# A change to a kernel

A Trainium2 kernel in Tile for eight cores. Each change is traced through the code before it is run; then its result is given, and at the end why.

## The inputs

From the reference program:

~~~python
kernel_name = 'mk_decoder_preln_d1_seqx_r4_97a3f2'
~~~

The reference program's inputs, by name, type and shape, before any split over the cores:

~~~text
x: bfloat16 [32, 112, 256]
ctx_1024: bfloat16 [32, 375, 256]
L0_attn_wq: bfloat16 [256, 8, 128]
L0_attn_wk: bfloat16 [256, 8, 128]
L0_attn_wv: bfloat16 [256, 8, 128]
L0_attn_wo: bfloat16 [8, 128, 256]
L0_ffn_w1: bfloat16 [1024, 256]
L0_ffn_b1: bfloat16 [1024]
L0_ffn_w2: bfloat16 [256, 1024]
L0_ffn_b2: bfloat16 [256]
~~~

## The kernel

This version passes the check below.

~~~python
import ml_dtypes
import numpy as np
import concourse.bass as bass
from concourse import mybir
BF = mybir.dt.bfloat16
F16 = mybir.dt.float16
F32 = mybir.dt.float32
I32 = mybir.dt.int32
ACT = mybir.ActivationFunctionType
ALU = mybir.AluOpType
AX = mybir.AxisListType
PSUM = bass.MemoryType.PSUM
NB, T, M, H, D, S2, F = 4, 112, 256, 8, 128, 375, 1024
G1 = 2.0 * 0.7978845608028654
G2 = 0.7978845608028654 * 0.044715
def input_shard_spec():
    return {
        "x": (("core_a", "core_b", "hbm"), None, None),
        "ctx_1024": (("core_a", "core_b", "hbm"), None, None),
    }
def _consts():
    parts, at = {}, 0
    pos = np.arange(T, dtype=np.float64)
    fr = 2500.0 ** (-np.arange(64, dtype=np.float64) / 64)
    rad = (pos[None, :] * fr[:, None]).astype(np.float32)
    cos = np.tile(np.cos(rad), (2, 1))
    sin = np.tile(np.sin(rad), (2, 1))
    parts["cos"] = cos
    parts["sin"] = np.concatenate([sin, -sin], axis=1)
    parts["eye"] = np.eye(128, dtype=np.float32)
    i = np.arange(128)
    m = np.where(i[None, :T] > i[:, None], np.float32(-1e30), np.float32(0))
    parts["mask"] = np.tile(m, (1, 4))
    mt = np.where(i[:, None] > i[None, :T], np.float32(-1e30), np.float32(0))
    parts["maskT"] = np.tile(mt, (1, 4))
    blk = np.zeros((128, 2), np.float32)
    blk[:64, 0] = 1
    blk[64:, 1] = 1
    parts["blk"] = blk
    bs = np.zeros((128, 4, T), np.float32)
    for c in range(4):
        bs[c, c] = 1
    bs[4] = 1
    parts["bsel"] = bs.reshape(128, -1)
    sel = np.zeros((128, 8, 128), np.float32)
    for k in range(16):
        sel[k, k // 2, (k % 2) * 64:(k % 2) * 64 + 64] = 1
    parts["sel"] = sel.reshape(128, -1)
    parts["ones"] = np.ones((128, 128), np.float32)
    where = {}
    for k, v in parts.items():
        where[k] = (at, v.shape[1])
        at += v.shape[1]
    return np.concatenate(list(parts.values()), axis=1).astype(ml_dtypes.bfloat16), where
def kernel(tc, ins, outs):
    nc = tc.nc
    out = outs[0]
    table, where = _consts()
    ctab = nc.inline_tensor(table)
    with (
        tc.tile_pool(name="cst", bufs=1) as cst,
        tc.tile_pool(name="wk", bufs=2) as wk,
        tc.tile_pool(name="ps", bufs=1, space=PSUM) as ps,
    ):
        x = cst.tile([T, NB, M], BF, name="x")
        nc.sync.dma_start(out=x[:], in_=ins["x"].rearrange("b t m -> t b m"))
        ct = cst.tile([128, table.shape[1]], BF, name="ct")
        nc.scalar.dma_start(out=ct[:], in_=ctab[:, :])
        wq = cst.tile([128, 2, H, D], BF, name="wq")
        wkk = cst.tile([128, 2, H, D], BF, name="wkk")
        wv = cst.tile([128, 2, H * D], BF, name="wv")
        nc.sync.dma_start(out=wq[:], in_=ins["L0_attn_wq"].rearrange("(c p) h d -> p c h d", c=2))
        nc.sync.dma_start(out=wkk[:], in_=ins["L0_attn_wk"].rearrange("(c p) h d -> p c h d", c=2))
        nc.sync.dma_start(out=wv[:], in_=ins["L0_attn_wv"].rearrange("(c p) h d -> p c (h d)", c=2))
        wqp = cst.tile([128, 2, 2, H, 64], BF, name="wqp")
        wkp = cst.tile([128, 2, 2, H, 64], BF, name="wkp")
        for d, w in ((wqp, wq), (wkp, wkk)):
            for e in range(2):
                nc.vector.tensor_copy(d[:, :, e], w[:, :, :, e * 64:(e + 1) * 64])
        cx = cst.tile([125, NB, 3, M], BF, name="cx")
        nc.sync.dma_start(out=cx[:], in_=ins["ctx_1024"].rearrange("b (c p) m -> p b c m", p=125))
        wo = cst.tile([128, H, M], BF, name="wo")
        nc.sync.dma_start(out=wo[:], in_=ins["L0_attn_wo"].rearrange("h d m -> d h m"))
        w1 = cst.tile([128, 8, M], BF, name="w1")
        nc.sync.dma_start(out=w1[:], in_=ins["L0_ffn_w1"].rearrange("(c p) i -> p c i", p=128))
        w2 = cst.tile([128, 2, F], BF, name="w2")
        nc.sync.dma_start(out=w2[:], in_=ins["L0_ffn_w2"].rearrange("(c p) f -> p c f", p=128))
        b1 = cst.tile([4, 2, 128], BF, name="b1")
        nc.sync.dma_start(out=b1[:], in_=ins["L0_ffn_b1"].rearrange("(g c p) -> c g p", g=2, c=4))
        b2 = cst.tile([1, M], BF, name="b2")
        nc.sync.dma_start(out=b2[:], in_=ins["L0_ffn_b2"].rearrange("(o m) -> o m", o=1))
        def C(name, rows=128):
            a, w = where[name]
            return ct[0:rows, a:a + w]
        eye = C("eye")
        eyeT = eye[0:T, 0:T]
        cosb = C("cos").unsqueeze(1).broadcast_to([128, 8, T])
        sinb = C("sin").rearrange("p (e t) -> p e t", e=2).unsqueeze(1).broadcast_to([128, 4, 2, T])
        mask, maskT = C("mask", T), C("maskT", T)
        blk, bsel, ones = C("blk"), C("bsel", 5), C("ones")
        sel = C("sel").rearrange("p (k m) -> p k m", k=8)
        rTs = [cst.tile([128, T], BF, name="rT%d" % i) for i in range(2)]
        for r in rTs:
            nc.gpsimd.memset(r[:], 0.0)
        nhalf = cst.tile([128, 1], F32, name="nhalf")
        nc.vector.memset(nhalf[:], -0.5)
        def bank(tag, shape, dt=F32, bufs=1):
            return ps.tile(shape, dt, tag=tag, bufs=bufs, name="p_" + tag)
        mm = nc.tensor.matmul
        def quant(dst, src, shape, back, tag):
            a = wk.tile(shape, BF, tag=tag + "a", bufs=1, name="qa_" + tag)
            nc.vector.tensor_scalar(a[:], src, -2.0, 127.0 / 64, ALU.max, ALU.min)
            f = wk.tile(shape, F16, tag=tag + "f", bufs=1, name="qf_" + tag)
            nc.vector.tensor_scalar(f[:], a[:], 64.0, 1536.0, ALU.mult, ALU.add)
            nc.vector.tensor_scalar(dst, f[:], 1536.0, back, ALU.subtract, ALU.mult)
        w1T = cst.tile([128, 2, F], BF, name="w1T")
        w2T = cst.tile([128, 8, M], BF, name="w2T")
        b1r = cst.tile([5, 2, 128], BF, name="b1r")
        corr = cst.tile([1, 2, M], BF, name="corr")
        def prep_ffn():
            w1q = cst.tile([128, 8, M], BF, name="w1q")
            quant(w1q[:], w1[:], [128, 8, M], 1.0 / 64, "w")
            w2q = cst.tile([128, 2, F], BF, name="w2q")
            quant(w2q[:], w2[:], [128, 2, F], 1.0 / 64, "w")
            for ic in range(2):
                p = bank("mx", [128, 8, 128], BF, 3)
                for c in range(8):
                    nc.tensor.transpose(p[:, c, :], w1q[:, c, ic * 128:(ic + 1) * 128], eye)
                nc.scalar.copy(w1T[:, ic, :], p[:].rearrange("p c f -> p (c f)"))
            for g in range(2):
                p = bank("mx", [128, 4, 2, 128], BF, 3)
                for c in range(4):
                    for oc in range(2):
                        f0 = (g * 4 + c) * 128
                        nc.tensor.transpose(p[:, c, oc, :], w2q[:, oc, f0:f0 + 128], eye)
                nc.scalar.copy(w2T[:, g * 4:(g + 1) * 4, :], p[:].rearrange("p c o f -> p c (o f)"))
            nc.vector.memset(b1r[:], 128.0)
            quant(b1r[0:4], b1[:], [4, 2, 128], 0.25, "b1")
            b2q = wk.tile([1, M], BF, bufs=1, name="b2q")
            quant(b2q[:], b2[:], [1, M], 0.25, "b2")
            n128 = cst.tile([128, 1], BF, name="n128")
            nc.vector.memset(n128[:], -128.0)
            p = bank("mx", [1, M], F32, 3)
            for c in range(8):
                mm(p[:], n128[:], w2T[:, c, :], start=(c == 0), stop=False)
            mm(p[:], ones[0:1, 0:1], b2q[:], start=False, stop=True)
            nc.scalar.copy(corr[:, 0, :], p[:])
            nc.vector.tensor_tensor(corr[:, 1, :], p[:], corr[:, 0, :], ALU.subtract)
        mv1 = cst.tile([T, NB, 2], F32, name="mv1")
        xT = cst.tile([128, NB, 2, T], BF, name="xT")
        def transpose_x(dst, src):
            p = bank("mx", [128, 2, T], BF, 3)
            for c in range(2):
                nc.tensor.transpose(p[:, c, :], src[:, c * 128:(c + 1) * 128], eyeT)
            nc.scalar.copy(dst, p[:])
        def ln1(b):
            st = wk.tile([T, 6], F32, tag="st", name="st")
            nc.vector.bn_stats(st[:], x[:, b, :])
            nc.vector.bn_aggr(mv1[:, b, :], st[:])
            xc = wk.tile([T, M], BF, tag="xc", name="xc")
            nc.vector.tensor_scalar(xc[:], x[:, b, :], mv1[:, b, 0:1], None, ALU.subtract)
            transpose_x(xT[:, b], xc)
        def ln_stats(xin):
            st = wk.tile([T, 6], F32, tag="st", name="st")
            nc.vector.bn_stats(st[:], xin)
            mv = wk.tile([T, 2], F32, tag="mv", bufs=4, name="mv")
            nc.vector.bn_aggr(mv[:], st[:])
            ve = wk.tile([T, 1], F32, tag="ve", bufs=4, name="ve")
            nc.vector.tensor_scalar(ve[:], mv[:, 1:2], 1e-5, None, ALU.add)
            rs = wk.tile([T, 1], F32, tag="rs", bufs=4, name="rs")
            nc.gpsimd.tensor_tensor(rs[:], ve[:], nhalf[0:T], ALU.pow)
            return mv, rs
        def qk_project(b, w, name):
            eo = wk.tile([128, 4, 2, T], BF, tag="eo" + name, name="eo" + name)
            sq = wk.tile([128, 4, 2, T], BF, tag="sq" + name, name="sq" + name)
            for u in range(2):
                p = bank("pj", [128, 2, 2, T], F32, 2)
                for pp in range(2):
                    pr = u * 2 + pp
                    for e in range(2):
                        for c in range(2):
                            mm(p[:, pp, e, :], w[:, c, e, 2 * pr:2 * pr + 2, :].rearrange("p h d -> p (h d)"), xT[:, b, c, :],
                               start=(c == 0), stop=(c == 1))
                nc.scalar.copy(eo[:, u * 2:u * 2 + 2], p[:])
                nc.scalar.square(sq[:, u * 2:u * 2 + 2], p[:])
            return eo, sq
        def attn(b):
            eq, sqq = qk_project(b, wqp, "q")
            ek, sqk = qk_project(b, wkp, "k")
            V = wk.tile([T, H, D], BF, tag="V", name="V")
            ss = bank("sm", [T, 2, H], F32, 1)
            for n, s in enumerate((sqq, sqk)):
                for pr in range(4):
                    for e in range(2):
                        mm(ss[:, n, 2 * pr:2 * pr + 2], s[:, pr, e, :], blk, start=(e == 0), stop=(e == 1))
            xs = wk.tile([T, 17], F32, tag="xs", name="xs")
            ep = wk.tile([T, 1], F32, tag="ep", name="ep")
            nc.vector.tensor_scalar(xs[:, 16:17], mv1[:, b, 1:2], 1e-5, None, ALU.add)
            nc.vector.tensor_scalar(ep[:], xs[:, 16:17], 128e-6, None, ALU.mult)
            nc.vector.tensor_scalar(xs[:, 0:16], ss[:].rearrange("p a h -> p (a h)"), ep[:], None, ALU.add)
            y = wk.tile([T, 17], F32, tag="y", name="y")
            t = wk.tile([T, 17], F32, tag="t", name="t")
            nc.vector.tensor_scalar(y[:].bitcast(I32), xs[:].bitcast(I32), 1, None, ALU.logical_shift_right)
            nc.vector.tensor_scalar(y[:].bitcast(I32), y[:].bitcast(I32), -1.0, float(0x5F3759DF), ALU.mult, ALU.add)
            rb = wk.tile([T, 16], BF, tag="rb", name="rb")
            for it in range(2):
                nc.vector.tensor_tensor(t[:], y[:], y[:], ALU.mult)
                nc.vector.scalar_tensor_tensor(t[:], t[:], -0.5, xs[:], ALU.mult, ALU.mult)
                if it == 0:
                    nc.vector.scalar_tensor_tensor(y[:], t[:], 1.5, y[:], ALU.add, ALU.mult)
                else:
                    y2 = wk.tile([T, 17], F32, tag="y2", name="y2")
                    nc.vector.scalar_tensor_tensor(y2[:], t[:], 1.5, y[:], ALU.add, ALU.mult)
                    nc.vector.scalar_tensor_tensor(rb[:], t[:, 0:16], 1.5, y[:, 0:16], ALU.add, ALU.mult)
            for hf in range(2):
                p = bank("pj", [T, 512], F32, 2)
                for c in range(2):
                    mm(p[:], xT[:, b, c, :], wv[:, c, hf * 512:(hf + 1) * 512], start=(c == 0), stop=(c == 1))
                nc.scalar.activation(V[:].rearrange("p h d -> p (h d)")[:, hf * 512:(hf + 1) * 512], p[:],
                                     ACT.Copy, scale=y2[:, 16:17])
            rot = []
            p = bank("mx", [16, T], BF, 3)
            nc.tensor.transpose(p[:], rb[:], eyeT)
            rT = rTs[b % 2]
            nc.scalar.copy(rT[0:16], p[:])
            for n, e0 in enumerate((eq, ek)):
                p = bank("mx", [128, 4, T], F32, 3)
                for pr in range(4):
                    mm(p[:, pr, :], sel[:, n * 4 + pr, :], rT[:], start=True, stop=True)
                rr = wk.tile([128, 4, T], BF, tag="rr%d" % n, name="rr")
                nc.scalar.copy(rr[:], p[:])
                A = wk.tile([128, 4, 2, T], BF, tag="A%d" % n, name="A")
                B = wk.tile([128, 4, 2, T], BF, tag="B%d" % n, name="B")
                R = wk.tile([128, 4, 2, T], BF, tag="R%d" % n, name="R")
                nc.vector.tensor_tensor(A[:].rearrange("p a e t -> p (a e) t"),
                                        e0[:].rearrange("p a e t -> p (a e) t"), cosb, ALU.mult)
                nc.vector.tensor_tensor(B[:], e0[:], sinb, ALU.mult)
                nc.vector.tensor_tensor(A[:], A[:], B[:, :, ::-1, :], ALU.add)
                nc.vector.tensor_tensor(R[:], A[:], rr[:].unsqueeze(2).broadcast_to([128, 4, 2, T]), ALU.mult)
                rot.append(R)
            Q, K = rot
            nm = wk.tile([T, 2, 4], BF, tag="nm", name="nm")
            for par in range(2):
                p = bank("s", [T, 4, T], F32, 2)
                r0 = par * 64
                mm(p[:].rearrange("p a t -> p (a t)"), eyeT, mask, start=True, stop=False)
                for pr in range(4):
                    for e in range(2):
                        mm(p[:, pr, :], Q[r0:r0 + 64, pr, e, :], K[r0:r0 + 64, pr, e, :], start=False,
                           stop=(pr == 3 and e == 1))
                nc.vector.tensor_reduce(nm[:, par, :], p[:], AX.X, ALU.max, negate=True)
            PT = wk.tile([T, 2, 4, T], BF, tag="PT", name="PT")
            for par in range(2):
                p = bank("s", [T, 4, T], F32, 2)
                r0 = par * 64
                mm(p[:].rearrange("p a t -> p (a t)"), eyeT, maskT, start=True, stop=False)
                for pr in range(4):
                    mm(p[:, pr, :], nm[:, par, pr:pr + 1].broadcast_to([T, T]), eyeT, start=False, stop=False)
                for pr in range(4):
                    for e in range(2):
                        mm(p[:, pr, :], K[r0:r0 + 64, pr, e, :], Q[r0:r0 + 64, pr, e, :], start=False,
                           stop=(pr == 3 and e == 1))
                nc.scalar.activation(PT[:, par], p[:], ACT.Exp)
            O = wk.tile([T, H, D], BF, tag="O", name="O")
            sm = bank("sm", [T, H], F32, 1)
            for h in range(H):
                mm(sm[:, h:h + 1], PT[:, h % 2, h // 2, :], ones[0:T, 0:1], start=True, stop=True)
            ri = wk.tile([T, H], F32, tag="ri", name="ri")
            nc.vector.reciprocal(ri[:], sm[:])
            for hf in range(2):
                p = bank("mx", [T, 4, D], F32, 3)
                for k in range(4):
                    h = hf * 4 + k
                    mm(p[:, k, :], PT[:, h % 2, h // 2, :], V[:, h, :], start=True, stop=True)
                nc.vector.tensor_tensor(O[:, hf * 4:hf * 4 + 4, :], p[:],
                                        ri[:, hf * 4:hf * 4 + 4].unsqueeze(2).broadcast_to([T, 4, D]), ALU.mult)
            p = bank("mx", [128, H, T], BF, 3)
            for h in range(H):
                nc.tensor.transpose(p[:, h, :], O[:, h, :], eyeT)
            OT = wk.tile([128, H, T], BF, tag="OT", name="OT")
            nc.scalar.copy(OT[:], p[:])
            p = bank("mx", [T, M], F32, 3)
            for h in range(H):
                mm(p[:], OT[:, h, :], wo[:, h, :], start=(h == 0), stop=(h == H - 1))
            x1 = wk.tile([T, M], F32, tag="x1", name="x1")
            nc.vector.tensor_tensor(x1[:], p[:], x[:, b, :], ALU.add)
            return x1
        def ctx_T(b):
            p = bank("mx", [128, 2, 3, 128], BF, 3)
            for hc in range(2):
                for c in range(3):
                    nc.tensor.transpose(p[:, hc, c, 0:125], cx[:, b, c, hc * 128:(hc + 1) * 128],
                                        eye[0:125, 0:125])
            t = cst.tile([128, 2, 3, 125], BF, name="cT%d" % b)
            nc.scalar.copy(t[:], p[:, :, :, 0:125])
            return t
        def xattn(b, x1, cT):
            mv, rs = ln_stats(x1[:])
            xn = wk.tile([T, M], BF, tag="xn", name="xn")
            nc.vector.tensor_scalar(xn[:], x1[:], mv[:, 0:1], rs[:], ALU.subtract, ALU.mult)
            xnT = wk.tile([128, 2, T], BF, tag="xnT", name="xnT")
            transpose_x(xnT[:], xn)
            p = bank("mx", [125, 3, T], F32, 3)
            for c in range(3):
                for hc in range(2):
                    mm(p[:, c, :], cT[:, hc, c, :], xnT[:, hc, :], start=(hc == 0), stop=(hc == 1))
            h2 = wk.tile([125, 3, T], BF, tag="h2", name="h2")
            nc.scalar.square(h2[:], p[:])
            nc.vector.tensor_scalar(h2[:], h2[:], G2, G1 / 2, ALU.mult, ALU.add)
            z = wk.tile([125, 3, T], BF, tag="z", name="z")
            nc.vector.tensor_tensor(z[:], p[:], h2[:], ALU.mult)
            th = wk.tile([125, 3, T], BF, tag="th", name="th")
            nc.scalar.activation(th[:], z[:], ACT.Tanh)
            g = wk.tile([125, 3, T], BF, tag="g", name="g")
            nc.vector.scalar_tensor_tensor(g[:], th[:], 1.0, p[:], ALU.add, ALU.mult)
            p2 = bank("mx", [T, M], F32, 3)
            for c in range(3):
                mm(p2[:], g[:, c, :], cx[:, b, c, :], start=(c == 0), stop=(c == 2))
            x2 = wk.tile([T, M], F32, tag="x2", name="x2")
            nc.vector.scalar_tensor_tensor(x2[:], p2[:], 0.5, x1[:], ALU.mult, ALU.add)
            return x2
        def ffn(b, x2, mine):
            mv, rs = ln_stats(x2[:])
            rs16 = wk.tile([T, 1], F32, tag="rs16", name="rs16")
            nc.vector.tensor_scalar(rs16[:], rs[:], 16.0, None, ALU.mult)
            xf = wk.tile([T, M], F32, tag="xf", name="xf")
            nc.vector.tensor_scalar(xf[:], x2[:], mv[:, 0:1], rs16[:], ALU.subtract, ALU.mult)
            xr = wk.tile([T, M], BF, tag="xr", name="xr")
            nc.vector.tensor_scalar(xr[:], xf[:], 12582912.0, 12582912.0, ALU.add, ALU.subtract)
            nc.vector.tensor_scalar(xr[:], xr[:], -128.0, 127.0, ALU.max, ALU.min)
            xqT = wk.tile([128, 2, T], BF, tag="xqT", name="xqT")
            transpose_x(xqT[:], xr)
            hq = wk.tile([128, 8, T], BF, tag="hq", name="hq")
            for g in range(2):
                p = bank("mx", [128, 4, T], F32, 3)
                mm(p[:].rearrange("p c t -> p (c t)"), b1r[:, g, :], bsel, start=True, stop=False)
                for c in range(4):
                    for ic in range(2):
                        f0 = (g * 4 + c) * 128
                        mm(p[:, c, :], w1T[:, ic, f0:f0 + 128], xqT[:, ic, :], start=False, stop=(c == 3 and ic == 1))
                nc.vector.tensor_scalar(hq[:, g * 4:g * 4 + 4, :], p[:], 128.0, 255.0, ALU.max, ALU.min)
            p = bank("mx", [T, M], F32, 3)
            for k in range(2):
                mm(p[:], ones[0:1, 0:T], corr[:, k, :], start=(k == 0), stop=False)
            for c in range(8):
                mm(p[:], hq[:, c, :], w2T[:, c, :], start=False, stop=(c == 7))
            nc.vector.scalar_tensor_tensor(mine, p[:], 1.0 / 16, x2[:], ALU.mult, ALU.add)
        for b in range(NB):
            ln1(b)
        mine = [cst.tile([T, M], BF, name="mine%d" % b) for b in range(NB)]
        every = [cst.tile([T, 8, M], BF, name="every%d" % b) for b in range(NB)]
        cTs = []
        for b in range(NB):
            x1 = attn(b)
            cT = ctx_T(b)
            if b == 0:
                prep_ffn()
            x2 = xattn(b, x1, cT)
            ffn(b, x2, mine[b][:])
        with tc.collective(replica_groups=[list(range(8))], shared_outs=[e[:] for e in every], sems=NB) as cc:
            for b in range(NB):
                inc = cc.remote_dma_broadcast_einops(every[b][:], mine[b][:], remote_sem=cc.sems[b],
                                                     repeat="R p f -> S p R f")
                cc.wait_inc(cc.sems[b], inc, acquire=[every[b][:]])
        for b in range(NB):
            nc.sync.dma_start(out=out.rearrange("(r b) t m -> b t r m", b=NB)[b], in_=every[b][:])
~~~

## The check

Each version is built for the chip and then run in the instruction-level simulator with its race detector on. The run must end, and the outputs must be finite and agree with the reference within bounds. A version can fail by a data race, a semaphore race, a deadlock, NaN or inf, wrong values, a read of memory that it has not written, or a refusal by the build. The simulator fills memory that was never written with NaN and refuses most reads of bytes that still belong to an earlier tile. Tile gives a tile its slot at its first write; tiles of one tag take their slots in the order in which the code first writes them, while other ready work may be reordered; a deadlock over slots is found when the kernel is built.

## Change 1, to the kernel above

~~~diff
--- before.py
+++ after.py
@@ -11,6 +11,7 @@
 AX = mybir.AxisListType
 PSUM = bass.MemoryType.PSUM
 NB, T, M, H, D, S2, F = 4, 112, 256, 8, 128, 375, 1024
+SKEW, PREP = (0, 2, 4, 6), 3
 G1 = 2.0 * 0.7978845608028654
 G2 = 0.7978845608028654 * 0.044715
 def input_shard_spec():
@@ -31,8 +32,6 @@
     i = np.arange(128)
     m = np.where(i[None, :T] > i[:, None], np.float32(-1e30), np.float32(0))
     parts["mask"] = np.tile(m, (1, 4))
-    mt = np.where(i[:, None] > i[None, :T], np.float32(-1e30), np.float32(0))
-    parts["maskT"] = np.tile(mt, (1, 4))
     blk = np.zeros((128, 2), np.float32)
     blk[:64, 0] = 1
     blk[64:, 1] = 1
@@ -42,8 +41,8 @@
         bs[c, c] = 1
     bs[4] = 1
     parts["bsel"] = bs.reshape(128, -1)
-    sel = np.zeros((128, 8, 128), np.float32)
-    for k in range(16):
+    sel = np.zeros((128, 4, 128), np.float32)
+    for k in range(8):
         sel[k, k // 2, (k % 2) * 64:(k % 2) * 64 + 64] = 1
     parts["sel"] = sel.reshape(128, -1)
     parts["ones"] = np.ones((128, 128), np.float32)
@@ -59,7 +58,7 @@
     ctab = nc.inline_tensor(table)
     with (
         tc.tile_pool(name="cst", bufs=1) as cst,
-        tc.tile_pool(name="wk", bufs=2) as wk,
+        tc.tile_pool(name="wk", bufs=NB) as wk,
         tc.tile_pool(name="ps", bufs=1, space=PSUM) as ps,
     ):
         x = cst.tile([T, NB, M], BF, name="x")
@@ -96,103 +95,130 @@
         eyeT = eye[0:T, 0:T]
         cosb = C("cos").unsqueeze(1).broadcast_to([128, 8, T])
         sinb = C("sin").rearrange("p (e t) -> p e t", e=2).unsqueeze(1).broadcast_to([128, 4, 2, T])
-        mask, maskT = C("mask", T), C("maskT", T)
+        mask = C("mask", T)
         blk, bsel, ones = C("blk"), C("bsel", 5), C("ones")
-        sel = C("sel").rearrange("p (k m) -> p k m", k=8)
-        rTs = [cst.tile([128, T], BF, name="rT%d" % i) for i in range(2)]
+        sel = C("sel").rearrange("p (k m) -> p k m", k=4)
+        rTs = [cst.tile([128, T], BF, name="rT%d" % i) for i in range(NB)]
         for r in rTs:
             nc.gpsimd.memset(r[:], 0.0)
+        eyef = cst.tile([2, 2], F32, name="eyef")
+        nc.vector.tensor_copy(eyef[:], eye[0:2, 0:2])
         nhalf = cst.tile([128, 1], F32, name="nhalf")
         nc.vector.memset(nhalf[:], -0.5)
-        def bank(tag, shape, dt=F32, bufs=1):
-            return ps.tile(shape, dt, tag=tag, bufs=bufs, name="p_" + tag)
+        def bank(shape, dt=F32):
+            return ps.tile(shape, dt, tag="p", bufs=8, name="p")
         mm = nc.tensor.matmul
-        def quant(dst, src, shape, back, tag):
+        def quant(dst, src, shape, back, tag, eng):
             a = wk.tile(shape, BF, tag=tag + "a", bufs=1, name="qa_" + tag)
             nc.vector.tensor_scalar(a[:], src, -2.0, 127.0 / 64, ALU.max, ALU.min)
             f = wk.tile(shape, F16, tag=tag + "f", bufs=1, name="qf_" + tag)
-            nc.vector.tensor_scalar(f[:], a[:], 64.0, 1536.0, ALU.mult, ALU.add)
-            nc.vector.tensor_scalar(dst, f[:], 1536.0, back, ALU.subtract, ALU.mult)
+            eng.tensor_scalar(f[:], a[:], 64.0, 1536.0, ALU.mult, ALU.add)
+            eng.tensor_scalar(dst, f[:], 1536.0, back, ALU.subtract, ALU.mult)
         w1T = cst.tile([128, 2, F], BF, name="w1T")
         w2T = cst.tile([128, 8, M], BF, name="w2T")
         b1r = cst.tile([5, 2, 128], BF, name="b1r")
-        corr = cst.tile([1, 2, M], BF, name="corr")
+        corr = cst.tile([2, M], BF, name="corr")
         def prep_ffn():
             w1q = cst.tile([128, 8, M], BF, name="w1q")
-            quant(w1q[:], w1[:], [128, 8, M], 1.0 / 64, "w")
+            quant(w1q[:], w1[:], [128, 8, M], 1.0 / 64, "w", nc.gpsimd)
             w2q = cst.tile([128, 2, F], BF, name="w2q")
-            quant(w2q[:], w2[:], [128, 2, F], 1.0 / 64, "w")
+            quant(w2q[:], w2[:], [128, 2, F], 1.0 / 64, "w", nc.gpsimd)
+            nc.vector.memset(b1r[:], 128.0)
+            quant(b1r[0:4], b1[:], [4, 2, 128], 0.25, "b1", nc.vector)
+            b2q = cst.tile([1, M], BF, name="b2q")
+            quant(b2q[:], b2[:], [1, M], 0.25, "b2", nc.vector)
+            yield
             for ic in range(2):
-                p = bank("mx", [128, 8, 128], BF, 3)
+                p = bank([128, 8, 128], BF)
                 for c in range(8):
                     nc.tensor.transpose(p[:, c, :], w1q[:, c, ic * 128:(ic + 1) * 128], eye)
-                nc.scalar.copy(w1T[:, ic, :], p[:].rearrange("p c f -> p (c f)"))
+                nc.vector.tensor_copy(w1T[:, ic, :], p[:].rearrange("p c f -> p (c f)"))
+                yield
             for g in range(2):
-                p = bank("mx", [128, 4, 2, 128], BF, 3)
+                p = bank([128, 4, 2, 128], BF)
                 for c in range(4):
                     for oc in range(2):
                         f0 = (g * 4 + c) * 128
                         nc.tensor.transpose(p[:, c, oc, :], w2q[:, oc, f0:f0 + 128], eye)
-                nc.scalar.copy(w2T[:, g * 4:(g + 1) * 4, :], p[:].rearrange("p c o f -> p c (o f)"))
-            nc.vector.memset(b1r[:], 128.0)
-            quant(b1r[0:4], b1[:], [4, 2, 128], 0.25, "b1")
-            b2q = wk.tile([1, M], BF, bufs=1, name="b2q")
-            quant(b2q[:], b2[:], [1, M], 0.25, "b2")
-            n128 = cst.tile([128, 1], BF, name="n128")
+                nc.vector.tensor_copy(w2T[:, g * 4:(g + 1) * 4, :], p[:].rearrange("p c o f -> p c (o f)"))
+                yield
+            n128 = cst.tile([128, 2], BF, name="n128")
             nc.vector.memset(n128[:], -128.0)
-            p = bank("mx", [1, M], F32, 3)
+            p = bank([2, M], F32)
             for c in range(8):
                 mm(p[:], n128[:], w2T[:, c, :], start=(c == 0), stop=False)
-            mm(p[:], ones[0:1, 0:1], b2q[:], start=False, stop=True)
-            nc.scalar.copy(corr[:, 0, :], p[:])
-            nc.vector.tensor_tensor(corr[:, 1, :], p[:], corr[:, 0, :], ALU.subtract)
+            mm(p[:], ones[0:1, 0:2], b2q[:], start=False, stop=True)
+            hi = cst.tile([2, M], BF, name="hi")
+            lo = cst.tile([2, M], BF, name="lo")
+            nc.vector.tensor_copy(hi[:], p[:])
+            nc.vector.tensor_tensor(lo[:], p[:], hi[:], ALU.subtract)
+            nc.vector.tensor_scalar(hi[:], hi[:], eyef[0:2, 0:1], None, ALU.mult)
+            nc.vector.scalar_tensor_tensor(corr[:], lo[:], eyef[0:2, 1:2], hi[:], ALU.mult, ALU.add)
+            yield
         mv1 = cst.tile([T, NB, 2], F32, name="mv1")
         xT = cst.tile([128, NB, 2, T], BF, name="xT")
-        def transpose_x(dst, src):
-            p = bank("mx", [128, 2, T], BF, 3)
+        def transpose_x(dst, src, clip=None):
+            p = bank([128, 2, T], BF)
             for c in range(2):
                 nc.tensor.transpose(p[:, c, :], src[:, c * 128:(c + 1) * 128], eyeT)
-            nc.scalar.copy(dst, p[:])
-        def ln1(b):
+            if clip is None:
+                nc.vector.tensor_copy(dst, p[:])
+            else:
+                nc.vector.tensor_scalar(dst, p[:], clip, None, ALU.max)
+        def ln_stats(xin, div):
+            st = wk.tile([T, 6], F32, tag="st", name="st")
+            nc.vector.bn_stats(st[:], xin)
+            mv = wk.tile([T, 2], F32, tag="mv", name="mv")
+            nc.vector.bn_aggr(mv[:], st[:])
+            ve = wk.tile([T, 1], F32, tag="ve", name="ve")
+            nc.vector.tensor_scalar(ve[:], mv[:, 1:2], 1e-5, 1.0 / div, ALU.add, ALU.mult)
+            rs = wk.tile([T, 1], F32, tag="rs", name="rs")
+            nc.gpsimd.tensor_tensor(rs[:], ve[:], nhalf[0:T], ALU.pow)
+            return mv, rs
+        def project(b, w, name, u, eo, sq):
+            p = bank([128, 2, 2, T], F32)
+            for pp in range(2):
+                pr = u * 2 + pp
+                for e in range(2):
+                    for c in range(2):
+                        mm(p[:, pp, e, :], w[:, c, e, 2 * pr:2 * pr + 2, :].rearrange("p h d -> p (h d)"),
+                           xT[:, b, c, :], start=(c == 0), stop=(c == 1))
+            nc.scalar.copy(eo[:, u * 2:u * 2 + 2], p[:])
+            nc.scalar.square(sq[:, u * 2:u * 2 + 2], p[:])
+        def batch(b, mine):
             st = wk.tile([T, 6], F32, tag="st", name="st")
             nc.vector.bn_stats(st[:], x[:, b, :])
             nc.vector.bn_aggr(mv1[:, b, :], st[:])
             xc = wk.tile([T, M], BF, tag="xc", name="xc")
             nc.vector.tensor_scalar(xc[:], x[:, b, :], mv1[:, b, 0:1], None, ALU.subtract)
             transpose_x(xT[:, b], xc)
-        def ln_stats(xin):
-            st = wk.tile([T, 6], F32, tag="st", name="st")
-            nc.vector.bn_stats(st[:], xin)
-            mv = wk.tile([T, 2], F32, tag="mv", bufs=4, name="mv")
-            nc.vector.bn_aggr(mv[:], st[:])
-            ve = wk.tile([T, 1], F32, tag="ve", bufs=4, name="ve")
-            nc.vector.tensor_scalar(ve[:], mv[:, 1:2], 1e-5, None, ALU.add)
-            rs = wk.tile([T, 1], F32, tag="rs", bufs=4, name="rs")
-            nc.gpsimd.tensor_tensor(rs[:], ve[:], nhalf[0:T], ALU.pow)
-            return mv, rs
-        def qk_project(b, w, name):
-            eo = wk.tile([128, 4, 2, T], BF, tag="eo" + name, name="eo" + name)
-            sq = wk.tile([128, 4, 2, T], BF, tag="sq" + name, name="sq" + name)
-            for u in range(2):
-                p = bank("pj", [128, 2, 2, T], F32, 2)
-                for pp in range(2):
-                    pr = u * 2 + pp
-                    for e in range(2):
-                        for c in range(2):
-                            mm(p[:, pp, e, :], w[:, c, e, 2 * pr:2 * pr + 2, :].rearrange("p h d -> p (h d)"), xT[:, b, c, :],
-                               start=(c == 0), stop=(c == 1))
-                nc.scalar.copy(eo[:, u * 2:u * 2 + 2], p[:])
-                nc.scalar.square(sq[:, u * 2:u * 2 + 2], p[:])
-            return eo, sq
-        def attn(b):
-            eq, sqq = qk_project(b, wqp, "q")
-            ek, sqk = qk_project(b, wkp, "k")
-            V = wk.tile([T, H, D], BF, tag="V", name="V")
-            ss = bank("sm", [T, 2, H], F32, 1)
-            for n, s in enumerate((sqq, sqk)):
+            yield
+            ss = None
+            tabs = []
+            for n, w in ((1, wkp), (0, wqp)):
+                nm_ = "qk"[n]
+                eo = wk.tile([128, 4, 2, T], BF, tag="eo" + nm_, name="eo" + nm_)
+                sq = wk.tile([128, 4, 2, T], BF, tag="sq" + nm_, name="sq" + nm_)
+                project(b, w, nm_, 0, eo, sq)
+                yield
+                project(b, w, nm_, 1, eo, sq)
+                A = wk.tile([128, 4, 2, T], BF, tag="A" + nm_, name="A")
+                B = wk.tile([128, 4, 2, T], BF, tag="B" + nm_, name="B")
+                nc.gpsimd.tensor_tensor(B[:], eo[:], sinb, ALU.mult)
+                nc.vector.tensor_tensor(A[:].rearrange("p a e t -> p (a e) t"),
+                                        eo[:].rearrange("p a e t -> p (a e) t"), cosb, ALU.mult)
+                tabs.append((A, B, sq))
+                yield
+            (Ak, Bk, sqk), (Aq, Bq, sqq) = tabs
+            nc.vector.tensor_tensor(Ak[:], Ak[:], Bk[:, :, ::-1, :], ALU.add)
+            Q = wk.tile([128, 4, 2, T], BF, tag="Q", name="Q")
+            nc.gpsimd.tensor_tensor(Q[:], Aq[:], Bq[:, :, ::-1, :], ALU.add)
+            ss = bank([T, 2, H], F32)
+            for n, s in ((1, sqk), (0, sqq)):
                 for pr in range(4):
                     for e in range(2):
                         mm(ss[:, n, 2 * pr:2 * pr + 2], s[:, pr, e, :], blk, start=(e == 0), stop=(e == 1))
+            yield
             xs = wk.tile([T, 17], F32, tag="xs", name="xs")
             ep = wk.tile([T, 1], F32, tag="ep", name="ep")
             nc.vector.tensor_scalar(xs[:, 16:17], mv1[:, b, 1:2], 1e-5, None, ALU.add)
@@ -202,105 +228,97 @@
             t = wk.tile([T, 17], F32, tag="t", name="t")
             nc.vector.tensor_scalar(y[:].bitcast(I32), xs[:].bitcast(I32), 1, None, ALU.logical_shift_right)
             nc.vector.tensor_scalar(y[:].bitcast(I32), y[:].bitcast(I32), -1.0, float(0x5F3759DF), ALU.mult, ALU.add)
-            rb = wk.tile([T, 16], BF, tag="rb", name="rb")
+            rb = wk.tile([T, 8], BF, tag="rb", name="rb")
+            y2 = wk.tile([T, 17], F32, tag="y2", name="y2")
             for it in range(2):
                 nc.vector.tensor_tensor(t[:], y[:], y[:], ALU.mult)
                 nc.vector.scalar_tensor_tensor(t[:], t[:], -0.5, xs[:], ALU.mult, ALU.mult)
                 if it == 0:
                     nc.vector.scalar_tensor_tensor(y[:], t[:], 1.5, y[:], ALU.add, ALU.mult)
                 else:
-                    y2 = wk.tile([T, 17], F32, tag="y2", name="y2")
+                    nc.vector.scalar_tensor_tensor(rb[:], t[:, 8:16], 1.5, y[:, 8:16], ALU.add, ALU.mult)
                     nc.vector.scalar_tensor_tensor(y2[:], t[:], 1.5, y[:], ALU.add, ALU.mult)
-                    nc.vector.scalar_tensor_tensor(rb[:], t[:, 0:16], 1.5, y[:, 0:16], ALU.add, ALU.mult)
+            p = bank([8, T], BF)
+            nc.tensor.transpose(p[:], rb[:], eyeT)
+            rT = rTs[b]
+            nc.scalar.copy(rT[0:8], p[:])
+            p = bank([128, 4, T], F32)
+            for pr in range(4):
+                mm(p[:, pr, :], sel[:, pr, :], rT[:], start=True, stop=True)
+            rr = wk.tile([128, 4, T], BF, tag="rr", name="rr")
+            nc.scalar.copy(rr[:], p[:])
+            K = wk.tile([128, 4, 2, T], BF, tag="K", name="K")
+            nc.vector.tensor_tensor(K[:], Ak[:], rr[:].unsqueeze(2).broadcast_to([128, 4, 2, T]), ALU.mult)
+            yield
+            V = wk.tile([T, H, D], BF, tag="V", name="V")
             for hf in range(2):
-                p = bank("pj", [T, 512], F32, 2)
+                p = bank([T, 512], F32)
                 for c in range(2):
                     mm(p[:], xT[:, b, c, :], wv[:, c, hf * 512:(hf + 1) * 512], start=(c == 0), stop=(c == 1))
                 nc.scalar.activation(V[:].rearrange("p h d -> p (h d)")[:, hf * 512:(hf + 1) * 512], p[:],
                                      ACT.Copy, scale=y2[:, 16:17])
-            rot = []
-            p = bank("mx", [16, T], BF, 3)
-            nc.tensor.transpose(p[:], rb[:], eyeT)
-            rT = rTs[b % 2]
-            nc.scalar.copy(rT[0:16], p[:])
-            for n, e0 in enumerate((eq, ek)):
-                p = bank("mx", [128, 4, T], F32, 3)
-                for pr in range(4):
-                    mm(p[:, pr, :], sel[:, n * 4 + pr, :], rT[:], start=True, stop=True)
-                rr = wk.tile([128, 4, T], BF, tag="rr%d" % n, name="rr")
-                nc.scalar.copy(rr[:], p[:])
-                A = wk.tile([128, 4, 2, T], BF, tag="A%d" % n, name="A")
-                B = wk.tile([128, 4, 2, T], BF, tag="B%d" % n, name="B")
-                R = wk.tile([128, 4, 2, T], BF, tag="R%d" % n, name="R")
-                nc.vector.tensor_tensor(A[:].rearrange("p a e t -> p (a e) t"),
-                                        e0[:].rearrange("p a e t -> p (a e) t"), cosb, ALU.mult)
-                nc.vector.tensor_tensor(B[:], e0[:], sinb, ALU.mult)
-                nc.vector.tensor_tensor(A[:], A[:], B[:, :, ::-1, :], ALU.add)
-                nc.vector.tensor_tensor(R[:], A[:], rr[:].unsqueeze(2).broadcast_to([128, 4, 2, T]), ALU.mult)
-                rot.append(R)
-            Q, K = rot
-            nm = wk.tile([T, 2, 4], BF, tag="nm", name="nm")
+            yield
+            nm = wk.tile([T, 2, 4], F32, tag="nm", name="nm")
+            bias = wk.tile([T, 2, 4], F32, tag="bias", name="bias")
+            P = wk.tile([T, 2, 4, T], BF, tag="P", name="P")
+            sm = wk.tile([T, 2, 4], F32, tag="sm", name="sm")
+            ri = wk.tile([T, 2, 4], F32, tag="ri", name="ri")
+            rq = y2[:, 0:8].rearrange("p (a b) -> p b a", b=2)
+            banks = []
             for par in range(2):
-                p = bank("s", [T, 4, T], F32, 2)
+                p = bank([T, 4, T], F32)
                 r0 = par * 64
                 mm(p[:].rearrange("p a t -> p (a t)"), eyeT, mask, start=True, stop=False)
                 for pr in range(4):
                     for e in range(2):
                         mm(p[:, pr, :], Q[r0:r0 + 64, pr, e, :], K[r0:r0 + 64, pr, e, :], start=False,
                            stop=(pr == 3 and e == 1))
+                banks.append(p)
+            for par in range(2):
+                p = banks[par]
                 nc.vector.tensor_reduce(nm[:, par, :], p[:], AX.X, ALU.max, negate=True)
+                nc.vector.tensor_tensor(bias[:, par, :], nm[:, par, :], rq[:, par, :], ALU.mult)
+                for pr in range(4):
+                    nc.scalar.activation(P[:, par, pr, :], p[:, pr, :], ACT.Exp, bias=bias[:, par, pr:pr + 1],
+                                         scale=y2[:, 2 * pr + par:2 * pr + par + 1],
+                                         accum_out=sm[:, par, pr:pr + 1])
+                nc.vector.reciprocal(ri[:, par, :], sm[:, par, :])
+                nc.gpsimd.tensor_tensor(P[:, par], P[:, par], ri[:, par, :].unsqueeze(2).broadcast_to([T, 4, T]),
+                                        ALU.mult)
+                yield
+            p = bank([T, 2, 4, T], BF)
+            for par in range(2):
+                for pr in range(4):
+                    nc.tensor.transpose(p[:, par, pr, :], P[:, par, pr, :], eyeT)
             PT = wk.tile([T, 2, 4, T], BF, tag="PT", name="PT")
-            for par in range(2):
-                p = bank("s", [T, 4, T], F32, 2)
-                r0 = par * 64
-                mm(p[:].rearrange("p a t -> p (a t)"), eyeT, maskT, start=True, stop=False)
-                for pr in range(4):
-                    mm(p[:, pr, :], nm[:, par, pr:pr + 1].broadcast_to([T, T]), eyeT, start=False, stop=False)
-                for pr in range(4):
-                    for e in range(2):
-                        mm(p[:, pr, :], K[r0:r0 + 64, pr, e, :], Q[r0:r0 + 64, pr, e, :], start=False,
-                           stop=(pr == 3 and e == 1))
-                nc.scalar.activation(PT[:, par], p[:], ACT.Exp)
-            O = wk.tile([T, H, D], BF, tag="O", name="O")
-            sm = bank("sm", [T, H], F32, 1)
-            for h in range(H):
-                mm(sm[:, h:h + 1], PT[:, h % 2, h // 2, :], ones[0:T, 0:1], start=True, stop=True)
-            ri = wk.tile([T, H], F32, tag="ri", name="ri")
-            nc.vector.reciprocal(ri[:], sm[:])
+            nc.vector.tensor_copy(PT[:], p[:])
+            yield
+            OT = wk.tile([128, H, T], BF, tag="OT", name="OT")
             for hf in range(2):
-                p = bank("mx", [T, 4, D], F32, 3)
+                p = bank([128, 4, T], F32)
                 for k in range(4):
                     h = hf * 4 + k
-                    mm(p[:, k, :], PT[:, h % 2, h // 2, :], V[:, h, :], start=True, stop=True)
-                nc.vector.tensor_tensor(O[:, hf * 4:hf * 4 + 4, :], p[:],
-                                        ri[:, hf * 4:hf * 4 + 4].unsqueeze(2).broadcast_to([T, 4, D]), ALU.mult)
-            p = bank("mx", [128, H, T], BF, 3)
-            for h in range(H):
-                nc.tensor.transpose(p[:, h, :], O[:, h, :], eyeT)
-            OT = wk.tile([128, H, T], BF, tag="OT", name="OT")
-            nc.scalar.copy(OT[:], p[:])
-            p = bank("mx", [T, M], F32, 3)
+                    mm(p[:, k, :], V[:, h, :], PT[:, h % 2, h // 2, :], start=True, stop=True)
+                nc.scalar.copy(OT[:, hf * 4:hf * 4 + 4, :], p[:])
+            p = bank([T, M], F32)
             for h in range(H):
                 mm(p[:], OT[:, h, :], wo[:, h, :], start=(h == 0), stop=(h == H - 1))
             x1 = wk.tile([T, M], F32, tag="x1", name="x1")
             nc.vector.tensor_tensor(x1[:], p[:], x[:, b, :], ALU.add)
-            return x1
-        def ctx_T(b):
-            p = bank("mx", [128, 2, 3, 128], BF, 3)
+            yield
+            p = bank([128, 2, 3, 128], BF)
             for hc in range(2):
                 for c in range(3):
-                    nc.tensor.transpose(p[:, hc, c, 0:125], cx[:, b, c, hc * 128:(hc + 1) * 128],
-                                        eye[0:125, 0:125])
-            t = cst.tile([128, 2, 3, 125], BF, name="cT%d" % b)
-            nc.scalar.copy(t[:], p[:, :, :, 0:125])
-            return t
-        def xattn(b, x1, cT):
-            mv, rs = ln_stats(x1[:])
+                    nc.tensor.transpose(p[:, hc, c, 0:125], cx[:, b, c, hc * 128:(hc + 1) * 128], eye[0:125, 0:125])
+            cT = cst.tile([128, 2, 3, 125], BF, name="cT%d" % b)
+            nc.vector.tensor_copy(cT[:], p[:, :, :, 0:125])
+            mv, rs = ln_stats(x1[:], 1.0)
             xn = wk.tile([T, M], BF, tag="xn", name="xn")
             nc.vector.tensor_scalar(xn[:], x1[:], mv[:, 0:1], rs[:], ALU.subtract, ALU.mult)
             xnT = wk.tile([128, 2, T], BF, tag="xnT", name="xnT")
             transpose_x(xnT[:], xn)
-            p = bank("mx", [125, 3, T], F32, 3)
+            yield
+            p = bank([125, 3, T], F32)
             for c in range(3):
                 for hc in range(2):
                     mm(p[:, c, :], cT[:, hc, c, :], xnT[:, hc, :], start=(hc == 0), stop=(hc == 1))
@@ -313,50 +331,53 @@
             nc.scalar.activation(th[:], z[:], ACT.Tanh)
             g = wk.tile([125, 3, T], BF, tag="g", name="g")
             nc.vector.scalar_tensor_tensor(g[:], th[:], 1.0, p[:], ALU.add, ALU.mult)
-            p2 = bank("mx", [T, M], F32, 3)
+            yield
+            p2 = bank([T, M], F32)
             for c in range(3):
                 mm(p2[:], g[:, c, :], cx[:, b, c, :], start=(c == 0), stop=(c == 2))
             x2 = wk.tile([T, M], F32, tag="x2", name="x2")
             nc.vector.scalar_tensor_tensor(x2[:], p2[:], 0.5, x1[:], ALU.mult, ALU.add)
-            return x2
-        def ffn(b, x2, mine):
-            mv, rs = ln_stats(x2[:])
-            rs16 = wk.tile([T, 1], F32, tag="rs16", name="rs16")
-            nc.vector.tensor_scalar(rs16[:], rs[:], 16.0, None, ALU.mult)
-            xf = wk.tile([T, M], F32, tag="xf", name="xf")
-            nc.vector.tensor_scalar(xf[:], x2[:], mv[:, 0:1], rs16[:], ALU.subtract, ALU.mult)
+            yield
+            mv, rs16 = ln_stats(x2[:], 256.0)
+            nmean = wk.tile([T, 1], F32, tag="nmean", name="nmean")
+            nc.vector.tensor_scalar(nmean[:], mv[:, 0:1], -1.0, None, ALU.mult)
+            fb = wk.tile([T, 1], F32, tag="fb", name="fb")
+            nc.vector.tensor_scalar(fb[:], rs16[:], nmean[:], 1536.0, ALU.mult, ALU.add)
+            xf = wk.tile([T, M], F16, tag="xf", name="xf")
+            nc.vector.tensor_scalar(xf[:], x2[:], rs16[:], fb[:], ALU.mult, ALU.add)
             xr = wk.tile([T, M], BF, tag="xr", name="xr")
-            nc.vector.tensor_scalar(xr[:], xf[:], 12582912.0, 12582912.0, ALU.add, ALU.subtract)
-            nc.vector.tensor_scalar(xr[:], xr[:], -128.0, 127.0, ALU.max, ALU.min)
+            nc.vector.tensor_scalar(xr[:], xf[:], 1663.0, 1536.0, ALU.min, ALU.subtract)
             xqT = wk.tile([128, 2, T], BF, tag="xqT", name="xqT")
-            transpose_x(xqT[:], xr)
+            transpose_x(xqT[:], xr, -128.0)
+            yield
             hq = wk.tile([128, 8, T], BF, tag="hq", name="hq")
             for g in range(2):
-                p = bank("mx", [128, 4, T], F32, 3)
+                p = bank([128, 4, T], F32)
                 mm(p[:].rearrange("p c t -> p (c t)"), b1r[:, g, :], bsel, start=True, stop=False)
                 for c in range(4):
                     for ic in range(2):
                         f0 = (g * 4 + c) * 128
                         mm(p[:, c, :], w1T[:, ic, f0:f0 + 128], xqT[:, ic, :], start=False, stop=(c == 3 and ic == 1))
                 nc.vector.tensor_scalar(hq[:, g * 4:g * 4 + 4, :], p[:], 128.0, 255.0, ALU.max, ALU.min)
-            p = bank("mx", [T, M], F32, 3)
-            for k in range(2):
-                mm(p[:], ones[0:1, 0:T], corr[:, k, :], start=(k == 0), stop=False)
+            yield
+            p = bank([T, M], F32)
+            mm(p[:], ones[0:2, 0:T], corr[:], start=True, stop=False)
             for c in range(8):
                 mm(p[:], hq[:, c, :], w2T[:, c, :], start=False, stop=(c == 7))
             nc.vector.scalar_tensor_tensor(mine, p[:], 1.0 / 16, x2[:], ALU.mult, ALU.add)
-        for b in range(NB):
-            ln1(b)
+            yield
         mine = [cst.tile([T, M], BF, name="mine%d" % b) for b in range(NB)]
         every = [cst.tile([T, 8, M], BF, name="every%d" % b) for b in range(NB)]
-        cTs = []
-        for b in range(NB):
-            x1 = attn(b)
-            cT = ctx_T(b)
-            if b == 0:
-                prep_ffn()
-            x2 = xattn(b, x1, cT)
-            ffn(b, x2, mine[b][:])
+        todo = sorted([(SKEW[b], b, batch(b, mine[b][:])) for b in range(NB)] + [(PREP, NB, prep_ffn())],
+                      key=lambda v: v[:2])
+        while todo:
+            at, b, g = todo.pop(0)
+            try:
+                next(g)
+            except StopIteration:
+                continue
+            todo.append((at + 1, b, g))
+            todo.sort(key=lambda v: v[:2])
         with tc.collective(replica_groups=[list(range(8))], shared_outs=[e[:] for e in every], sems=NB) as cc:
             for b in range(NB):
                 inc = cc.remote_dma_broadcast_einops(every[b][:], mine[b][:], remote_sem=cc.sems[b],
~~~

### Trace

1. Hunks in order.
   - Globals gain `SKEW, PREP`. `maskT` leaves the table and `sel` shrinks to 4 blocks.
   - `wk` goes from `bufs=2` to `bufs=NB`, which is 4. `rTs` goes from 2 to 4 tiles, and `eyef` is new.
   - `bank` now uses one PSUM tag "p" with 8 slots.
   - `quant` takes an engine. `prep_ffn` becomes a generator, with `corr` as [2, M] and `hi`, `lo`, `b2q` in `cst`.
   - `batch` merges ln1, attn, ctx_T, xattn and ffn. It splits rope between GpSimd and VectorE, scales only K, and folds the q scale into Exp with `accum_out`. It transposes P and multiplies V by PT.
   - The ffn rounding moves to F16 with offset 1536. A `todo` loop interleaves the five generators.

2. Table and `sel`. `C("mask", T)` and `sel` with k=4 match the parts: `sel[k, k // 2, ...]` for k 0..7 gives 4 blocks of 128. `rb` is [T, 8] from `t[:, 8:16]`, the k half, because `ss[:, n]` uses n=1 for k. `rT[0:8]` is copied and rows 8 to 127 are zero from `nc.gpsimd.memset(r[:], 0.0)`. No unwritten row reaches the matmul.

3. Does `bufs=NB` on `wk` still fit SBUF? The Trainium skill's SBUF page gives 224 KiB active per partition on trn2, about 208 KiB (212,992 bytes) usable after the descriptor scratch. Each tag without its own `bufs` holds 4 slots sized to its largest tile, so the sum is formed in bytes per partition.
   - One slot of each large per-batch tag: `eoq`, `eok`, `sqq`, `sqk` are 4·2·112·2 = 1,792 each, 7,168. `Ak`, `Bk`, `Aq`, `Bq` are another 7,168. `Q` and `K` are 3,584.
   - `xc` 512, `rr` 896, `V` 2,048, giving 21,376 so far.
   - `P`, `PT`, `OT` at 1,792 each are 5,376; `x1` and `x2` are 2,048; `xn` 512; `xnT` 448; giving 29,760.
   - `h2`, `z`, `th`, `g` at 672 each are 2,688. `xf` 512, `xr` 512, `xqT` 448, `hq` 1,792. The total is 35,712 without the small statistics tiles.
   - Four slots: 142,848.
   - The `bufs=1` quant tags: `wa` 4,096, `wf` 4,096, and four of 512, together 10,240. `wk` is at least 153,088.

4. `cst` on the same measure.
   - `x` 2,048. `ct` has 112+224+128+448+2+448+512+128 = 2,002 columns, 4,004 bytes.
   - `wq`, `wkk`, `wv`, `wqp`, `wkp` at 4,096 each: 20,480. Running 26,532.
   - `cx` 4·3·256·2 = 6,144. `wo`, `w1`, `w2` 12,288. `b1`, `b2` 1,024. Running 45,988.
   - `rT` four times 224: 896. `w1T`, `w2T`, `w1q`, `w2q`: 16,384. `b1r`, `corr`, `b2q`, `hi`, `lo`: 2,560. Running 65,828.
   - `xT` 1,792. Four `cT` of 1,500: 6,000. Four `mine`: 2,048. Four `every` of 8·256·2 = 4,096: 16,384. Total 92,052.

5. The sum is 153,088 + 92,052 = 245,140 bytes. That is 32,148 above 212,992, and also 15,764 above the full 229,376 active bytes, before padding and small tiles. Could slots go unused and escape the count? No: each of the four `batch` generators writes each listed per-batch tag, and both pools stay open together to the end of the `with`. Could the old kernel have been over as well? It held a similar per-set size twice rather than four times, about 70 KB less, which is under the limit. The change of `wk` to four slots is therefore what overflows.

6. PSUM. The largest tiles are `[128, 8, 128]` and `[128, 4, 2, 128]` BF at 2,048 bytes and `[T, 512]` F32 at 2,048, one bank each, so 8 slots are exactly 16 KiB. Does `banks` held across a yield deadlock? Batch 0 writes two banks at step 8, and one stays open until step 9. In between, batch 1 at its step 6 takes two, batch 2 at its step 4 takes one, batch 3 at its step 2 takes one and `prep_ffn` takes one. None needs a later reader of the held bank, so its release depends on nothing that waits for a slot.

7. Order of prep against ffn. `prep_ffn` runs at 3 (quant), 4 and 5 (`w1T`), 6 and 7 (`w2T`), 8 (`corr`). Batch 0 reads `w1T` at 16 and `corr` at 17. The writers are traced first.

8. `corr`. `n128` is [128, 2], so both rows of p are equal. `hi` times the first `eyef` column keeps row 0; `lo` times the second plus `hi` puts `lo` in row 1. `mm(p[:], ones[0:2, 0:T], corr[:], ...)` adds both. Values hold, and all operands start at partition 0.

9. Softmax. `rq` maps `(a b) -> b a`, so `rq[:, par, pr]` is column 2·pr+par, matching `scale=y2[:, 2 * pr + par:...]`. The scale is positive, so the masked -1e30 stays large negative and finite. `sm` and `bias` are F32. GpSimd touches `P`, `ri`, `eo`, `A`, `B` only, all SBUF, which respects the PSUM rule.

10. FFN rounding. `ln_stats(x2[:], 256.0)` yields 16 times the inverse deviation. `xf` lies near 1536, where F16 spacing is 1. The lower clip moves into `transpose_x(xqT[:], xr, -128.0)`, and integers to 256 are exact in BF. The arithmetic agrees with the old form apart from rare rounding ties.

11. Weighing. Dataflow, banks and values raise no fault. The SBUF demand of about 239 KiB per partition against about 208 KiB usable is met at allocation, before any instruction runs and on every schedule. The forecast is a build refusal for lack of space; the only doubt is whether the allocator could overlay tags, and nothing printed shows that.

Verdict before the run: the build refuses it (chance of passing: 6 in 100).

### Result

The version was refused by the build.

~~~text
ValueError: Not enough space for pool "wk" with 152.5 kb per partition, max_allocated=0 in MemoryType.SB. There was 117.78125 kb per partition left
Pool allocated at kernel.py:72
~~~

## Trying a fix

Step 5 found this fault: the line with `bufs=NB` asks for the pool "wk" of the message, 152.5 kb against 117.78125 kb left. A repair has to free 34.72 kb; one slot fewer per default tag does so everywhere and keeps the interleaving.

~~~diff
--- before.py
+++ after.py
@@ -59,5 +59,5 @@
     with (
         tc.tile_pool(name="cst", bufs=1) as cst,
-        tc.tile_pool(name="wk", bufs=NB) as wk,
+        tc.tile_pool(name="wk", bufs=3) as wk,
         tc.tile_pool(name="ps", bufs=1, space=PSUM) as ps,
     ):
~~~

Less 10 kb of quant tags, 142.5 kb over four slots is 35.625 kb each, so three slots need 116.875 kb and leave 0.9 kb. Batch 3 now reuses batch 0's slots, six rounds later; the longest tile lifetime is four rounds, so no slot cycle should form. Any further SBUF demand from the collective, or a value fault in the rewritten arithmetic that the refusal hid, is the remaining risk. Chance of passing: 82 in 100.

The patched version passed the check.

The run confirms that three slots per default tag fit and that no slot deadlock, race or value fault follows; the patched version was not run on a chip. The patch cures the fault for the check. It gives up the fourth slot, so in a tag that each batch writes once, batch 3 has to wait for an earlier batch's tile to be released. The try's sentence that batch 3 reuses batch 0's slots six rounds later is false for `st`, `mv`, `ve` and `rs`: each batch writes `st` three times and the other three twice, so their slots come round in another order. Every tile of these four tags is last read in the round that writes it, so the conclusion of the try stands. Lowering `bufs` on the large tags alone is another place to mend.

## Why change 1 failed

The rule is the message's own: a pool must fit the space left per partition. The size in the message, 152.5 kb, is the sum over every slot of every tag, so the pool is reserved whole. The SBUF page of the Trainium skill, with roughly 208 KiB usable, agrees with it. The old pool's two slots for most tags kept the earlier kernel within the space. The sixteen small statistics tags, 768 bytes per slot after rounding up to 32, complete the sum of step 3.

On a chip. The build refuses this version, so no program exists and nothing reaches a chip.

The trace in hindsight. The forecast was right. Steps 3 to 5 decided it: four slots per tag, added up beside `cst`. The 153,088 bytes for `wk` was called "at least", and the message's 156,160 is that plus the small tags. The 92,052 for `cst` leaves 120,940, against 120,608 in the message.

Step 9 is false where it says GpSimd "touches `P`, `ri`, `eo`, `A`, `B` only": it also writes `Q`, through `nc.gpsimd.tensor_tensor(Q[:], Aq[:]...`, as well as the quant tiles, the `rTs` tiles and `rs`. All of these are SBUF, so the conclusion stands.

The refusal settles the doubt whether tags might be overlaid: they were not. It says nothing of steps 6 to 10. The patched version leaves that code as it is and passes, which bears out their conclusions on banks, order and values for three slots.

To carry over. When a change raises the `bufs` of a whole pool, multiply the largest tile of every tag without its own `bufs`, small tags included, by the new slot count, add the tags with their own `bufs` and the other open pools, and compare the sum with the usable SBUF per partition.
